# A change to a kernel

A Trainium2 kernel in Tile. Each change is traced through the code before it is run; then its result is given, and at the end why.

## The inputs

From the reference program:

~~~python
kernel_name = 'mk_decoder_preln_d1_seqx_r4_0e5453'
~~~

The reference program's inputs, by name, type and shape:

~~~text
x: float32 [8, 512, 256]
ctx_1024: float32 [8, 512, 256]
L0_attn_W_A: float32 [16, 256]
L0_attn_W_V: float32 [256, 256]
L0_attn_W_O: float32 [256, 256]
L0_attn_b_O: float32 [256]
L0_xattn_WK: float32 [256, 256]
L0_xattn_WV: float32 [256, 256]
L0_xattn_WQ: float32 [256, 256]
L0_ffn_router_w: float32 [256, 16]
L0_ffn_wg_r: float32 [16, 256, 64]
L0_ffn_wu_r: float32 [16, 256, 64]
L0_ffn_wd_r: float32 [16, 64, 256]
L0_ffn_wg_s: float32 [2, 256, 128]
L0_ffn_wu_s: float32 [2, 256, 128]
L0_ffn_wd_s: float32 [2, 128, 256]
~~~

## The kernel

This version passes the check below.

~~~python
from contextlib import ExitStack
import concourse.bass as bass
import concourse.tile as tile
from concourse import mybir
from concourse._compat import with_exitstack
from concourse.masks import make_causal_mask, make_identity
F32 = mybir.dt.float32
I32 = mybir.dt.int32
AF = mybir.ActivationFunctionType
ALU = mybir.AluOpType
AX = mybir.AxisListType
PSUM = bass.MemoryType.PSUM
DRAM = bass.MemoryType.DRAM
P = 128
B, S, D = 8, 512, 256
NT = S // P
KC = D // P
H, HD = 16, 16
NE = 16
MR = 64
NRT = NE * MR // P
NMT = NRT + 2
EPS = 1e-5
ZW = P + S
HPT = 4
MASKED = -1e30
def merged(*lists):
    at = [((i + 0.5) / len(x), n, i) for n, x in enumerate(lists) for i in range(len(x))]
    return [lists[n][i] for _, n, i in sorted(at)]
@with_exitstack
def decoder_layer(ctx: ExitStack, tc: tile.TileContext, x, ctxT, waT, wvT, woT, bo, wkT, xwv, wqT, wr, wg, wu, wd, out):
    nc = tc.nc
    const = ctx.enter_context(tc.tile_pool(name="const", bufs=1))
    sb = ctx.enter_context(tc.tile_pool(name="sb", bufs=2))
    small = ctx.enter_context(tc.tile_pool(name="small", bufs=4))
    dram = ctx.enter_context(tc.tile_pool(name="dram", bufs=2, space=DRAM))
    ps = ctx.enter_context(tc.tile_pool(name="ps", bufs=2, space=PSUM))
    st = [dict() for _ in range(B)]
    def load_x(b):
        st[b]["x"] = sb.tile([P, NT, D], F32, tag="x", bufs=4, name=f"x{b}")
        nc.sync.dma_start(out=st[b]["x"], in_=x[b].rearrange("(c p) d -> p c d", p=P))
    def load_ctx(b):
        st[b]["ctxT"] = sb.tile([P, KC, S], F32, tag="ctxT", bufs=1, name=f"ctxT{b}")
        nc.sync.dma_start(out=st[b]["ctxT"], in_=ctxT[b])
    load_x(0)
    ident = const.tile([P, P], F32, name="ident")
    make_identity(nc, ident)
    mask = const.tile([P, P], F32, name="mask")
    make_causal_mask(nc, mask, MASKED)
    power = const.tile([P, NT], F32, name="power")
    nc.gpsimd.memset(power, -0.5)
    rank_i = const.tile([P, NT, NE], I32, name="rank_i")
    nc.gpsimd.iota(rank_i, pattern=[[0, NT], [-1, NE]], base=NE, channel_multiplier=0)
    rank = const.tile([P, NT, NE], F32, name="rank")
    nc.vector.tensor_copy(rank, rank_i)
    def load(name, src, shape, tag=None):
        t = sb.tile(shape, F32, tag=tag, name=name) if tag else const.tile(shape, F32, name=name)
        nc.sync.dma_start(out=t, in_=src)
        return t
    wa_sb = load("wa_sb", waT, [P, KC, H])
    wv_sb = load("wv_sb", wvT, [P, KC, D])
    wq_sb = load("wq_sb", wqT, [P, KC, D], "qT")
    wk_sb = load("wk_sb", wkT, [P, KC, D], "v2")
    load_ctx(0)
    load_x(1)
    xwv_sb = load("xwv_sb", xwv, [P, KC, D])
    wo_sb = load("wo_sb", woT, [P, KC, D])
    bo_sb = load("bo_sb", bo.partition_broadcast(P), [P, 1, D])
    wr_sb = load("wr_sb", wr, [P, KC, NE])
    wg_sb = load("wg_sb", wg, [P, KC, NMT * P])
    wu_sb = load("wu_sb", wu, [P, KC, NMT * P])
    wd_sb = load("wd_sb", wd, [P, NMT, D])
    nc.vector.tensor_scalar_mul(wa_sb, wa_sb, HD ** -0.5)
    qk_sb = const.tile([P, KC, D], F32, name="qk_sb")
    for m in range(KC):
        pq = ps.tile([P, 512], F32, tag="mm", bufs=3, name=f"pqk{m}")
        for k in range(KC):
            nc.tensor.matmul(pq[:, :D], wq_sb[:, k, m * P:(m + 1) * P], wk_sb[:, k, :], start=(k == 0), stop=(k == KC - 1))
        nc.scalar.mul(qk_sb[:, m, :], pq[:, :D], D ** -0.5)
    vz_bufs = []
    for i in range(2):
        vz = const.tile([P, NT, H, 2 * HD], F32, name=f"vz{i}")
        nc.gpsimd.memset(vz, 0.0)
        vz_bufs.append(vz)
    def measured(src, c, stats):
        nc.vector.bn_stats(stats["bn"][:, c, :], src[:, c, :])
        nc.vector.bn_aggr(stats["mv"][:, c, :], stats["bn"][:, c, :])
    def new_stats(b, n):
        return {
            "bn": small.tile([P, NT, 6], F32, tag="bn", name=f"bn{n}_{b}"),
            "mv": small.tile([P, NT, 2], F32, tag="mv", name=f"mv{n}_{b}"),
            "rs": small.tile([P, NT], F32, tag="rs", name=f"rs{n}_{b}"),
        }
    def normed(b, src, stats, n, cs):
        lo, hi = cs[0], cs[-1] + 1
        ve = small.tile([P, NT], F32, tag="ve", name=f"ve{n}_{b}_{lo}")
        nc.vector.tensor_scalar_add(ve[:, lo:hi], stats["mv"][:, lo:hi, 1], EPS)
        nc.gpsimd.tensor_tensor(stats["rs"][:, lo:hi], ve[:, lo:hi], power[:, lo:hi], ALU.pow)
        got = []
        for c in cs:
            xn = sb.tile([P, D], F32, tag="xn", bufs=4, name=f"xn{n}_{b}_{c}")
            nc.vector.tensor_scalar(
                xn, src[:, c, :], stats["mv"][:, c, 0:1], stats["rs"][:, c:c + 1], ALU.subtract, ALU.mult
            )
            got.append(xn)
        return got
    def transposed(b, xns, dst, n, cs):
        w = len(cs) * P
        for k in range(KC):
            pt = ps.tile([P, 512], F32, tag="tr", bufs=2, name=f"pt{n}_{b}_{cs[0]}_{k}")
            for i, xn in enumerate(xns):
                nc.tensor.transpose(pt[:, i * P:(i + 1) * P], xn[:, k * P:(k + 1) * P], ident)
            to = dst[:, k, cs[0] * P:cs[0] * P + w]
            if k == 0:
                nc.scalar.copy(to, pt[:, :w])
            else:
                nc.vector.tensor_copy(to, pt[:, :w])
    def steps_front(b):
        s = st[b]
        steps = []
        def ln1(cs):
            def f():
                if cs[0] == 0:
                    s["st1"] = new_stats(b, 1)
                    s["xnT"] = sb.tile([P, KC, S], F32, tag="xT", bufs=4, name=f"xnT{b}")
                    if b + 2 < B:
                        load_x(b + 2)
                for c in cs:
                    measured(s["x"], c, s["st1"])
                s["xn1"] = normed(b, s["x"], s["st1"], 1, cs)
            return f
        def tr1(cs):
            def f():
                transposed(b, s["xn1"], s["xnT"], 1, cs)
            return f
        steps += [ln1([0, 1]), tr1([0, 1]), ln1([2, 3]), tr1([2, 3])]
        def zsoft():
            pz = ps.tile([P, 512], F32, tag="mm", bufs=3, name=f"pz{b}")
            for k in range(KC):
                nc.tensor.matmul(pz[:H, :], wa_sb[:, k, :], s["xnT"][:, k, :], start=(k == 0), stop=(k == KC - 1))
            nm = small.tile([H, 1], F32, tag="znm", name=f"znm{b}")
            nc.vector.tensor_reduce(nm, pz[:H, :], AX.X, ALU.max, negate=True)
            zp = sb.tile([H, ZW], F32, tag="zp", bufs=1, name=f"zp{b}")
            nc.gpsimd.memset(zp[:, :P], 0.0)
            zs = small.tile([H, 1], F32, tag="zs", name=f"zs{b}")
            nc.scalar.activation(zp[:, P:], pz[:H, :], AF.Exp, bias=nm, accum_out=zs)
            zr = small.tile([H, 1], F32, tag="zr", name=f"zr{b}")
            nc.vector.reciprocal(zr, zs)
            nc.vector.tensor_scalar_mul(zp[:, P:], zp[:, P:], zr)
            zd = dram.tile([H, ZW], F32, tag="zd", name=f"zd{b}")
            nc.sync.dma_start(out=zd, in_=zp)
            s["T"] = []
            for q in range(H // HPT):
                t = sb.tile([P, HPT, S], F32, tag="T", bufs=4, name=f"T{b}_{q}")
                src = bass.AP(zd.tensor, zd.offset + q * HPT * ZW + 1, [[1, P], [ZW, HPT], [1, S]])
                nc.sync.dma_start(out=t, in_=src)
                s["T"].append(t)
        steps.append(zsoft)
        def values(jp):
            def f():
                vz = vz_bufs[b % 2]
                pv = ps.tile([P, 2, D], F32, tag="mm", bufs=3, name=f"pv{b}_{jp}")
                xr = sb.tile([P, KC, 2, P], F32, tag="xr", bufs=1, name=f"xr{b}_{jp}")
                pair = s["xnT"][:, :, 2 * jp * P:2 * (jp + 1) * P]
                nc.scalar.copy(xr, pair.rearrange("p k (i t) -> p k i t", t=P)[:, :, :, ::-1])
                for i in range(2):
                    for k in range(KC):
                        nc.tensor.matmul(pv[:, i, :], xr[:, k, i, :], wv_sb[:, k, :], start=(k == 0), stop=(k == KC - 1))
                for o in range(2):
                    dst = vz[:, 2 * jp:2 * jp + 2, o::2, o * HD:(o + 1) * HD]
                    src = pv.rearrange("p i (h o d) -> p i h o d", o=2, d=HD)[:, :, :, o, :]
                    if o == 0:
                        nc.scalar.copy(dst, src)
                    else:
                        nc.vector.tensor_copy(dst, src)
            return f
        steps += [values(0), values(1)]
        def queries(m):
            def f():
                if m == 0:
                    s["qT"] = sb.tile([P, KC, S], F32, tag="qT", name=f"qT{b}")
                pq = ps.tile([P, 512], F32, tag="mm", bufs=3, name=f"pq{b}_{m}")
                for k in range(KC):
                    nc.tensor.matmul(pq, qk_sb[:, k, m * P:(m + 1) * P], s["ctxT"][:, k, :], start=(k == 0), stop=(k == KC - 1))
                nc.scalar.copy(s["qT"][:, m, :], pq)
            return f
        def context_values(jp):
            def f():
                if jp == 0:
                    s["v2"] = sb.tile([P, NT, D], F32, tag="v2", name=f"v2_{b}")
                pv = ps.tile([P, 2, D], F32, tag="mm", bufs=3, name=f"pv2_{b}_{jp}")
                for i in range(2):
                    j = 2 * jp + i
                    for k in range(KC):
                        nc.tensor.matmul(pv[:, i, :], s["ctxT"][:, k, j * P:(j + 1) * P], xwv_sb[:, k, :], start=(k == 0), stop=(k == KC - 1))
                nc.scalar.copy(s["v2"][:, 2 * jp:2 * jp + 2, :], pv)
                if jp == 1 and b + 1 < B:
                    load_ctx(b + 1)
            return f
        def bias():
            nc.gpsimd.tensor_tensor(s["x"], s["x"], bo_sb.to_broadcast([P, NT, D]), ALU.add)
        steps += [queries(0), queries(1), context_values(0), context_values(1), bias]
        return steps
    def steps_back(b):
        s = st[b]
        steps = []
        def conv(hh, jc):
            def f():
                if hh == 0 and jc == 0:
                    s["oT"] = sb.tile([P, KC, S], F32, tag="oT", bufs=1, name=f"oT{b}")
                if jc == 0:
                    s["pc"] = ps.tile([P, 512], F32, tag="mm", bufs=3, name=f"pc{b}_{hh}")
                for o in range(2):
                    for g in range(4):
                        h = 8 * hh + 2 * g + o
                        nc.tensor.matmul(
                            s["pc"][32 * g:32 * g + 32, jc * P:],
                            vz_bufs[b % 2][:, jc, h, :],
                            s["T"][h // HPT][:, h % HPT, :S - jc * P],
                            start=(jc == 0 and o == 0),
                            stop=(jc == NT - 1 and o == 1),
                        )
                if jc == NT - 1:
                    nc.scalar.copy(s["oT"][:, hh, :], s["pc"])
            return f
        steps += [conv(hh, jc) for hh in range(2) for jc in range(NT)]
        def proj(cp):
            def f():
                if cp == 0:
                    s["st2"] = new_stats(b, 2)
                    s["kT"] = sb.tile([P, KC, S], F32, tag="xT", bufs=4, name=f"kT{b}")
                po = ps.tile([P, 2, D], F32, tag="mm", bufs=3, name=f"po{b}_{cp}")
                for i in range(2):
                    c = 2 * cp + i
                    for k in range(KC):
                        nc.tensor.matmul(po[:, i, :], s["oT"][:, k, c * P:(c + 1) * P], wo_sb[:, k, :], start=(k == 0), stop=(k == KC - 1))
                xs = s["x"][:, 2 * cp:2 * cp + 2, :]
                nc.vector.tensor_tensor(xs, po, xs, ALU.add)
                for c in (2 * cp, 2 * cp + 1):
                    measured(s["x"], c, s["st2"])
                s["xn2", cp] = normed(b, s["x"], s["st2"], 2, [2 * cp, 2 * cp + 1])
            return f
        def tr2(cp):
            def f():
                transposed(b, s["xn2", cp], s["kT"], 2, [2 * cp, 2 * cp + 1])
            return f
        def scores(i):
            def f():
                w = (i + 1) * P
                pc = ps.tile([P, 512], F32, tag="mm", bufs=3, name=f"psc{b}_{i}")
                for k in range(KC):
                    nc.tensor.matmul(pc[:, :w], s["qT"][:, k, i * P:w], s["kT"][:, k, :w], start=(k == 0), stop=(k == KC - 1))
                nc.vector.tensor_tensor(pc[:, w - P:w], pc[:, w - P:w], mask, ALU.add)
                nm = small.tile([P, 1], F32, tag="nm", name=f"nm{b}_{i}")
                nc.vector.tensor_reduce(nm, pc[:, :w], AX.X, ALU.max, negate=True)
                pr = sb.tile([P, S], F32, tag="pr", name=f"pr{b}_{i}")
                sm = small.tile([P, 1], F32, tag="sm", name=f"sm{b}_{i}")
                nc.scalar.activation(pr[:, :w], pc[:, :w], AF.Exp, bias=nm, accum_out=sm)
                ri = small.tile([P, 1], F32, tag="ri", name=f"ri{b}_{i}")
                nc.vector.reciprocal(ri, sm)
                s["pr", i], s["ri", i] = pr, ri
            return f
        def probsT(i):
            def f():
                w = (i + 1) * P
                pt = ps.tile([P, 512], F32, tag="tr", bufs=2, name=f"ppt{b}_{i}")
                for j in range(i + 1):
                    nc.tensor.transpose(pt[:, j * P:(j + 1) * P], s["pr", i][:, j * P:(j + 1) * P], ident)
                s["pT", i] = sb.tile([P, S], F32, tag="pT", name=f"pT{b}_{i}")
                if i % 2 == 0:
                    nc.vector.tensor_copy(s["pT", i][:, :w], pt[:, :w])
                else:
                    nc.scalar.copy(s["pT", i][:, :w], pt[:, :w])
            return f
        def attend(i):
            def f():
                pa = ps.tile([P, 512], F32, tag="mm", bufs=3, name=f"pa{b}_{i}")
                for j in range(i + 1):
                    nc.tensor.matmul(pa[:, :D], s["pT", i][:, j * P:(j + 1) * P], s["v2"][:, j, :], start=(j == 0), stop=(j == i))
                xs = s["x"][:, i, :]
                nc.vector.scalar_tensor_tensor(xs, pa[:, :D], s["ri", i], xs, ALU.mult, ALU.add)
                if i == 0:
                    s["st3"] = new_stats(b, 3)
                    s["x2T"] = sb.tile([P, KC, S], F32, tag="xT", bufs=4, name=f"x2T{b}")
                measured(s["x"], i, s["st3"])
                if i % 2 == 1:
                    s["xn3", i // 2] = normed(b, s["x"], s["st3"], 3, [i - 1, i])
            return f
        def tr3(cp):
            def f():
                transposed(b, s["xn3", cp], s["x2T"], 3, [2 * cp, 2 * cp + 1])
            return f
        steps += [proj(0), proj(1), tr2(0), scores(0), scores(1), tr2(1), probsT(0), scores(2), probsT(1), attend(0), scores(3),
                  attend(1), probsT(2), attend(2), probsT(3), tr3(0), attend(3), tr3(1)]
        def router():
            pl = ps.tile([P, 512], F32, tag="mm", bufs=3, name=f"pl{b}")
            pl3 = pl[:, :NT * NE].rearrange("p (c e) -> p c e", e=NE)
            for c in range(NT):
                for k in range(KC):
                    nc.tensor.matmul(pl3[:, c, :], s["x2T"][:, k, c * P:(c + 1) * P], wr_sb[:, k, :], start=(k == 0), stop=(k == KC - 1))
            n = [0]
            def new(shape):
                n[0] += 1
                return small.tile(shape, F32, tag=f"r{n[0]}", bufs=1, name=f"r{n[0]}_{b}")
            def wide(t):
                return t.unsqueeze(2).to_broadcast([P, NT, NE])
            tt, red = nc.vector.tensor_tensor, nc.vector.tensor_reduce
            lm, sh, e, su, rc, pb = new([P, NT]), new([P, NT, NE]), new([P, NT, NE]), new([P, NT]), new([P, NT]), new([P, NT, NE])
            red(lm, pl3, AX.X, ALU.max)
            tt(sh, pl3, wide(lm), ALU.subtract)
            nc.scalar.activation(e, sh, AF.Exp)
            red(su, e, AX.X, ALU.add)
            nc.vector.reciprocal(rc, su)
            tt(pb, e, wide(rc), ALU.mult)
            one, top = [], []
            left = pb
            for r in range(2):
                mx, eq, fi, oh = new([P, NT]), new([P, NT, NE]), new([P, NT]), new([P, NT, NE])
                red(mx, left, AX.X, ALU.max)
                tt(eq, left, wide(mx), ALU.is_equal)
                tt(eq, eq, rank, ALU.mult)
                red(fi, eq, AX.X, ALU.max)
                tt(oh, eq, wide(fi), ALU.is_equal)
                one.append(oh)
                top.append(mx)
                if r == 0:
                    left = new([P, NT, NE])
                    nc.vector.scalar_tensor_tensor(left, oh, -2.0, pb, ALU.mult, ALU.add)
            ts = new([P, NT])
            tt(ts, top[0], top[1], ALU.add)
            nc.vector.tensor_scalar_add(ts, ts, 1e-9)
            tr = new([P, NT])
            nc.vector.reciprocal(tr, ts)
            for r in range(2):
                tt(top[r], top[r], tr, ALU.mult)
                tt(one[r], one[r], wide(top[r]), ALU.mult)
            cb = new([P, NT, NE])
            tt(cb, one[0], one[1], ALU.add)
            s["cb"] = cb
        def spread():
            pt = ps.tile([P, 512], F32, tag="tr", bufs=2, name=f"pcb{b}")
            for c in range(NT):
                nc.tensor.transpose(pt[:NE, c * P:(c + 1) * P], s["cb"][:, c, :], ident)
            cT = sb.tile([NE, S], F32, tag="cT", bufs=1, name=f"cT{b}")
            nc.scalar.copy(cT, pt[:NE, :])
            cd = dram.tile([NE, S], F32, tag="cd", name=f"cd{b}")
            nc.sync.dma_start(out=cd, in_=cT)
            s["cB"] = []
            for q in range(2):
                t = sb.tile([P, NRT // 2, S], F32, tag="cB", bufs=2, name=f"cB{b}_{q}")
                for o in range(2):
                    src = bass.AP(cd.tensor, cd.offset + (q * NE // 2 + o) * S, [[0, MR], [2 * S, NRT // 2], [1, S]])
                    nc.sync.dma_start(out=t[o * MR:(o + 1) * MR], in_=src)
                s["cB"].append(t)
        steps += [router, spread]
        return steps
    def steps_ffn(b):
        s = st[b]
        steps = []
        def hidden(mt):
            def f():
                pg = ps.tile([P, 512], F32, tag="gu", bufs=3, name=f"pg{b}_{mt}")
                pu = ps.tile([P, 512], F32, tag="gu", bufs=3, name=f"pu{b}_{mt}")
                for w, p in ((wg_sb, pg), (wu_sb, pu)):
                    for k in range(KC):
                        nc.tensor.matmul(p, w[:, k, mt * P:(mt + 1) * P], s["x2T"][:, k, :], start=(k == 0), stop=(k == KC - 1))
                t = sb.tile([P, S], F32, tag="t", name=f"t{b}_{mt}")
                nc.scalar.activation(t, pg, AF.Tanh, scale=0.5)
                nc.vector.scalar_tensor_tensor(t, t, 1.0, pg, ALU.add, ALU.mult)
                if mt < NRT:
                    nc.gpsimd.tensor_tensor(t, t, s["cB"][mt // (NRT // 2)][:, mt % (NRT // 2), :], ALU.mult)
                h = sb.tile([P, S], F32, tag="h", bufs=10, name=f"h{b}_{mt}")
                nc.vector.scalar_tensor_tensor(h, t, 0.5, pu, ALU.mult, ALU.mult)
                s["h", mt] = h
            return f
        order = [NRT, NRT + 1, *range(NRT)]
        steps += [hidden(mt) for mt in order]
        def down(c):
            def f():
                if c % 2 == 0:
                    s["pd"] = ps.tile([P, 2, D], F32, tag="gu", bufs=3, name=f"pd{b}_{c}")
                for n, mt in enumerate(order):
                    nc.tensor.matmul(s["pd"][:, c % 2, :], s["h", mt][:, c * P:(c + 1) * P], wd_sb[:, mt, :], start=(n == 0), stop=(n == NMT - 1))
                if c % 2 == 1:
                    xs = s["x"][:, c - 1:c + 1, :]
                    nc.vector.tensor_tensor(xs, s["pd"], xs, ALU.add)
                    nc.sync.dma_start(out=out[b].rearrange("(c p) d -> p c d", p=P)[:, c - 1:c + 1, :], in_=xs)
            return f
        steps += [down(c) for c in range(NT)]
        return steps
    for f in steps_front(0):
        f()
    for b in range(B):
        now = [steps_back(b)]
        if b > 0:
            now.append(steps_ffn(b - 1))
        if b + 1 < B:
            now.append(steps_front(b + 1))
        for f in merged(*now):
            f()
    for f in steps_ffn(B - 1):
        f()
_OUTS = [((B, S, D), "float32")]
def _laid_out(i):
    import numpy as np
    def rows(a):
        return a.reshape(-1, P, a.shape[-1]).transpose(1, 0, 2)
    def experts(r, s):
        return rows(np.concatenate([r.transpose(1, 0, 2).reshape(D, -1), s.transpose(1, 0, 2).reshape(D, -1)], axis=1))
    ctxT = i["ctx_1024"].reshape(B, S, KC, P).transpose(0, 3, 2, 1)
    return {
        "x": i["x"],
        "ctxT": ctxT,
        "waT": rows(i["L0_attn_W_A"].T),
        "wvT": rows(i["L0_attn_W_V"].T),
        "woT": rows(i["L0_attn_W_O"].T),
        "bo": i["L0_attn_b_O"].reshape(1, D),
        "wkT": rows(i["L0_xattn_WK"].T),
        "xwv": rows(i["L0_xattn_WV"]),
        "wqT": rows(i["L0_xattn_WQ"].T),
        "wr": rows(i["L0_ffn_router_w"]),
        "wg": experts(i["L0_ffn_wg_r"], i["L0_ffn_wg_s"]),
        "wu": experts(i["L0_ffn_wu_r"], i["L0_ffn_wu_s"]),
        "wd": rows(np.concatenate([i["L0_ffn_wd_r"].reshape(-1, D), i["L0_ffn_wd_s"].reshape(-1, D)], axis=0)),
    }
def kernel(**inputs):
    import numpy as _np
    import concourse.bacc as _bacc
    import concourse.tile as _tile
    from concourse import mybir as _mybir
    from concourse.bass_utils import run_bass_kernel_spmd as _run
    nc = _bacc.Bacc("TRN2", target_bir_lowering=False, num_devices=1)
    arrays, args = {}, []
    for name, a in _laid_out({k: _np.asarray(v) for k, v in inputs.items()}).items():
        a = _np.ascontiguousarray(a)
        arrays[f"in_{name}_dram"] = a
        args.append(nc.dram_tensor(f"in_{name}_dram", a.shape, _mybir.dt.from_np(a.dtype), kind="ExternalInput").ap())
    for i, (shape, dtype) in enumerate(_OUTS):
        dt = _mybir.dt.from_np(_np.dtype(dtype))
        args.append(nc.dram_tensor(f"out_{i}_dram", shape, dt, kind="ExternalOutput").ap())
    with _tile.TileContext(nc) as tc:
        decoder_layer(tc, *args)
    r = _run(nc, [arrays], core_ids=[0])
    return r.results[0]["out_0_dram"]
~~~

## The check

Each version is built for the chip and then run in the instruction-level simulator with its race detector on. The run must end, and the outputs must be finite and agree with the reference within bounds. A version can fail by a data race, a semaphore race, a deadlock, NaN or inf, wrong values, a read of memory that it has not written, or a refusal by the build. The simulator fills memory that was never written with NaN and refuses most reads of bytes that still belong to an earlier tile. Tile gives a tile its slot at its first write; tiles of one tag take their slots in the order in which the code first writes them, while other ready work may be reordered; a deadlock over slots is found when the kernel is built. The race detector takes semaphore waits and drains, with what follows from them, as order. Queue order serves between TensorE's matmuls and transposes, except in the row-tile case below; on another engine it does not order a compute instruction's write after an earlier compute instruction's read, whatever the distance. It also counts as data races, when nothing orders them, two engines on one PSUM bank and 32-partition quadrant, reads included; two matmuls from different row tiles of one tiling mode into one bank and quadrant; and two Pool instructions in which different Q7 cores both read or both write the same 16 partitions, the cores being counted from each operand's start partition. A wait on an engine's compute instruction covers its earlier compute instructions. Most reads of SBUF or PSUM bytes last written under another tensor's name are refused, padding included.

## Change 1, to the kernel above

~~~diff
--- before.py
+++ after.py
@@ -1,4 +1,4 @@
-from contextlib import ExitStack
+from contextlib import ExitStack, nullcontext
 import concourse.bass as bass
 import concourse.tile as tile
 from concourse import mybir
@@ -20,6 +20,14 @@
 MR = 64
 NRT = NE * MR // P
 NMT = NRT + 2
+NSH = 2
+GROUPS = ((0, 1, 2, 3), (4, 5, 6, 7))
+XW = D + 2
+FAR = float(1 << 16)
+QT = 4
+def n_tiles(g):
+    n = (len(GROUPS[g]) * S * 2 + NE * (P - 1)) // P
+    return -(-n // QT) * QT
 EPS = 1e-5
 ZW = P + S
 HPT = 4
@@ -53,6 +61,20 @@
     nc.gpsimd.iota(rank_i, pattern=[[0, NT], [-1, NE]], base=NE, channel_multiplier=0)
     rank = const.tile([P, NT, NE], F32, name="rank")
     nc.vector.tensor_copy(rank, rank_i)
+    ones = const.tile([P, P], F32, name="ones")
+    nc.gpsimd.memset(ones, 1.0)
+    before = const.tile([P, P], F32, name="before")
+    nc.gpsimd.affine_select(out=before, in_=ones, compare_op=ALU.is_gt, fill=0.0, base=0, pattern=[[1, P]], channel_multiplier=-1)
+    def counted(name, shape, pattern, channel):
+        i = const.tile(shape, I32, name=f"{name}_i")
+        nc.gpsimd.iota(i, pattern=pattern, base=0, channel_multiplier=channel)
+        f = const.tile(shape, F32, name=name)
+        nc.vector.tensor_copy(f, i)
+        return f
+    nmax = max(len(g) for g in GROUPS) * NT
+    tok = counted("tok", [P, nmax], [[P, nmax]], 1)
+    own = tok[:, 0:1]
+    expert_no = counted("expert_no", [P, NE], [[1, NE]], 0)
     def load(name, src, shape, tag=None):
         t = sb.tile(shape, F32, tag=tag, name=name) if tag else const.tile(shape, F32, name=name)
         nc.sync.dma_start(out=t, in_=src)
@@ -67,9 +89,26 @@
     wo_sb = load("wo_sb", woT, [P, KC, D])
     bo_sb = load("bo_sb", bo.partition_broadcast(P), [P, 1, D])
     wr_sb = load("wr_sb", wr, [P, KC, NE])
-    wg_sb = load("wg_sb", wg, [P, KC, NMT * P])
-    wu_sb = load("wu_sb", wu, [P, KC, NMT * P])
-    wd_sb = load("wd_sb", wd, [P, NMT, D])
+    wg_sb = load("wg_sb", wg[:, :, NRT * P:], [P, KC, NSH * P])
+    wu_sb = load("wu_sb", wu[:, :, NRT * P:], [P, KC, NSH * P])
+    wd_sb = load("wd_sb", wd[:, NRT:, :], [P, NSH, D])
+    wgu_d = dram.tile([NE, P, 2, KC, MR], F32, tag="wgu_d", bufs=1, name="wgu_d")
+    for n, w in enumerate((wg, wu)):
+        for k in range(KC):
+            nc.scalar.dma_start(out=wgu_d[:, :, n, k, :], in_=w[:, k, :NE * MR].rearrange("p (e m) -> e p m", m=MR))
+    wdn_d = dram.tile([NE, MR, D], F32, tag="wdn_d", bufs=1, name="wdn_d")
+    for o in range(2):
+        nc.scalar.dma_start(out=wdn_d.rearrange("(t o) m d -> o t m d", o=2)[o], in_=wd[o * MR:(o + 1) * MR, :NRT, :].rearrange("m t d -> t m d"))
+    grp = []
+    for g, bs in enumerate(GROUPS):
+        n = len(bs) * S
+        first = const.tile([P, NE], F32, name=f"first{g}")
+        nc.vector.tensor_scalar_mul(first, expert_no, float(n))
+        grp.append({
+            "n": n, "first": first,
+            "xg": dram.tile([NE * n, XW], F32, tag=f"xg{g}", bufs=1, name=f"xg{g}"),
+            "yg": dram.tile([2 * n, D], F32, tag=f"yg{g}", bufs=1, name=f"yg{g}"),
+        })
     nc.vector.tensor_scalar_mul(wa_sb, wa_sb, HD ** -0.5)
     qk_sb = const.tile([P, KC, D], F32, name="qk_sb")
     for m in range(KC):
@@ -91,14 +130,14 @@
             "mv": small.tile([P, NT, 2], F32, tag="mv", name=f"mv{n}_{b}"),
             "rs": small.tile([P, NT], F32, tag="rs", name=f"rs{n}_{b}"),
         }
-    def normed(b, src, stats, n, cs):
+    def normed(b, src, stats, n, cs, into=None):
         lo, hi = cs[0], cs[-1] + 1
         ve = small.tile([P, NT], F32, tag="ve", name=f"ve{n}_{b}_{lo}")
         nc.vector.tensor_scalar_add(ve[:, lo:hi], stats["mv"][:, lo:hi, 1], EPS)
         nc.gpsimd.tensor_tensor(stats["rs"][:, lo:hi], ve[:, lo:hi], power[:, lo:hi], ALU.pow)
         got = []
         for c in cs:
-            xn = sb.tile([P, D], F32, tag="xn", bufs=4, name=f"xn{n}_{b}_{c}")
+            xn = into[:, c, 2:] if into is not None else sb.tile([P, D], F32, tag="xn", bufs=4, name=f"xn{n}_{b}_{c}")
             nc.vector.tensor_scalar(
                 xn, src[:, c, :], stats["mv"][:, c, 0:1], stats["rs"][:, c:c + 1], ALU.subtract, ALU.mult
             )
@@ -281,10 +320,12 @@
                 nc.vector.scalar_tensor_tensor(xs, pa[:, :D], s["ri", i], xs, ALU.mult, ALU.add)
                 if i == 0:
                     s["st3"] = new_stats(b, 3)
+                    s["row"] = [sb.tile([P, NT, XW], F32, tag="row", bufs=4, name=f"row{b}_{r}") for r in range(2)]
                     s["x2T"] = sb.tile([P, KC, S], F32, tag="xT", bufs=4, name=f"x2T{b}")
                 measured(s["x"], i, s["st3"])
                 if i % 2 == 1:
-                    s["xn3", i // 2] = normed(b, s["x"], s["st3"], 3, [i - 1, i])
+                    s["xn3", i // 2] = normed(b, s["x"], s["st3"], 3, [i - 1, i], s["row"][0])
+                    nc.gpsimd.tensor_copy(s["row"][1][:, i - 1:i + 1, 2:], s["row"][0][:, i - 1:i + 1, 2:])
             return f
         def tr3(cp):
             def f():
@@ -332,29 +373,50 @@
             tr = new([P, NT])
             nc.vector.reciprocal(tr, ts)
             for r in range(2):
-                tt(top[r], top[r], tr, ALU.mult)
-                tt(one[r], one[r], wide(top[r]), ALU.mult)
-            cb = new([P, NT, NE])
-            tt(cb, one[0], one[1], ALU.add)
-            s["cb"] = cb
-        def spread():
-            pt = ps.tile([P, 512], F32, tag="tr", bufs=2, name=f"pcb{b}")
+                tt(s["row"][r][:, :, 1], top[r], tr, ALU.mult)
+            s["oh"] = one
+        def ranked():
+            g, bi = where[b]
+            G = grp[g]
+            tt, red = nc.vector.tensor_tensor, nc.vector.tensor_reduce
+            both = small.tile([P, NT, NE], F32, tag="both", bufs=1, name=f"both{b}")
+            tt(both, s["oh"][0], s["oh"][1], ALU.add)
+            pk = ps.tile([P, 2, NT, NE], F32, tag="mm", bufs=3, name=f"pk{b}")
+            nc.tensor.matmul(pk[:, 0], before, both, start=True, stop=True)
+            nc.tensor.matmul(pk[:, 1], ones, both, start=True, stop=True)
+            run = small.tile([P, NT + 1, NE], F32, tag="run", bufs=2, name=f"run{b}")
+            nc.vector.tensor_copy(run[:, 0], G["first"] if bi == 0 else G["run"][:, NT])
             for c in range(NT):
-                nc.tensor.transpose(pt[:NE, c * P:(c + 1) * P], s["cb"][:, c, :], ident)
-            cT = sb.tile([NE, S], F32, tag="cT", bufs=1, name=f"cT{b}")
-            nc.scalar.copy(cT, pt[:NE, :])
-            cd = dram.tile([NE, S], F32, tag="cd", name=f"cd{b}")
-            nc.sync.dma_start(out=cd, in_=cT)
-            s["cB"] = []
-            for q in range(2):
-                t = sb.tile([P, NRT // 2, S], F32, tag="cB", bufs=2, name=f"cB{b}_{q}")
-                for o in range(2):
-                    src = bass.AP(cd.tensor, cd.offset + (q * NE // 2 + o) * S, [[0, MR], [2 * S, NRT // 2], [1, S]])
-                    nc.sync.dma_start(out=t[o * MR:(o + 1) * MR], in_=src)
-                s["cB"].append(t)
-        steps += [router, spread]
+                tt(run[:, c + 1], run[:, c], pk[:, 1, c], ALU.add)
+            G["run"] = run
+            at = small.tile([P, NT, NE], F32, tag="at", bufs=1, name=f"at{b}")
+            tt(at, pk[:, 0], run[:, :NT], ALU.add)
+            place = small.tile([P, 2, NT], I32, tag="place", bufs=2, name=f"place{b}")
+            for r in range(2):
+                hit = small.tile([P, NT, NE], F32, tag="hit", bufs=2, name=f"hit{b}_{r}")
+                tt(hit, s["oh"][r], at, ALU.mult)
+                spot = small.tile([P, NT], F32, tag="spot", bufs=2, name=f"spot{b}_{r}")
+                red(spot, hit, AX.X, ALU.add)
+                nc.vector.tensor_copy(place[:, r], spot)
+                nc.vector.tensor_scalar_add(s["row"][r][:, :, 0], tok[:, bi * NT:(bi + 1) * NT], float(r * G["n"]))
+            s["place"] = place
+        def send(r):
+            def f():
+                g, bi = where[b]
+                for c in range(NT):
+                    ins = nc.gpsimd.indirect_dma_start(
+                        out=grp[g]["xg"][:, :],
+                        out_offset=bass.IndirectOffsetOnAxis(ap=s["place"][:, r, c:c + 1], axis=0),
+                        in_=s["row"][r][:, c, :],
+                        in_offset=None,
+                    ).ins
+                    if (bi, c, r) != (0, 0, 0):
+                        tc.declare_no_dep(ins, group=f"send{g}", reason="rows of different places")
+                    tc.add_to_no_dep_group(f"send{g}", ins)
+            return f
+        steps += [router, ranked, send(0), send(1)]
         return steps
-    def steps_ffn(b):
+    def steps_shared(b):
         s = st[b]
         steps = []
         def hidden(mt):
@@ -367,38 +429,196 @@
                 t = sb.tile([P, S], F32, tag="t", name=f"t{b}_{mt}")
                 nc.scalar.activation(t, pg, AF.Tanh, scale=0.5)
                 nc.vector.scalar_tensor_tensor(t, t, 1.0, pg, ALU.add, ALU.mult)
-                if mt < NRT:
-                    nc.gpsimd.tensor_tensor(t, t, s["cB"][mt // (NRT // 2)][:, mt % (NRT // 2), :], ALU.mult)
-                h = sb.tile([P, S], F32, tag="h", bufs=10, name=f"h{b}_{mt}")
+                h = sb.tile([P, S], F32, tag="h", bufs=2, name=f"h{b}_{mt}")
                 nc.vector.scalar_tensor_tensor(h, t, 0.5, pu, ALU.mult, ALU.mult)
                 s["h", mt] = h
             return f
-        order = [NRT, NRT + 1, *range(NRT)]
-        steps += [hidden(mt) for mt in order]
-        def down(c):
-            def f():
-                if c % 2 == 0:
-                    s["pd"] = ps.tile([P, 2, D], F32, tag="gu", bufs=3, name=f"pd{b}_{c}")
-                for n, mt in enumerate(order):
-                    nc.tensor.matmul(s["pd"][:, c % 2, :], s["h", mt][:, c * P:(c + 1) * P], wd_sb[:, mt, :], start=(n == 0), stop=(n == NMT - 1))
-                if c % 2 == 1:
-                    xs = s["x"][:, c - 1:c + 1, :]
-                    nc.vector.tensor_tensor(xs, s["pd"], xs, ALU.add)
-                    nc.sync.dma_start(out=out[b].rearrange("(c p) d -> p c d", p=P)[:, c - 1:c + 1, :], in_=xs)
-            return f
-        steps += [down(c) for c in range(NT)]
+        steps += [hidden(mt) for mt in range(NSH)]
+        def down(cp):
+            def f():
+                pd = ps.tile([P, 2, D], F32, tag="gu", bufs=3, name=f"pd{b}_{cp}")
+                for i in range(2):
+                    c = 2 * cp + i
+                    for mt in range(NSH):
+                        nc.tensor.matmul(pd[:, i, :], s["h", mt][:, c * P:(c + 1) * P], wd_sb[:, mt, :], start=(mt == 0), stop=(mt == NSH - 1))
+                xs = s["x"][:, 2 * cp:2 * cp + 2, :]
+                nc.vector.tensor_tensor(xs, pd, xs, ALU.add)
+                if cp == 1:
+                    s["kept"] = dram.tile([P, NT, D], F32, tag="kept", bufs=B, name=f"kept{b}")
+                    nc.sync.dma_start(out=s["kept"], in_=s["x"])
+            return f
+        steps += [down(cp) for cp in range(2)]
         return steps
+    def tiled(g):
+        G = grp[g]
+        T = n_tiles(g)
+        tt = nc.vector.tensor_tensor
+        def new(n, shape=(P, NE), dt=F32):
+            return small.tile(list(shape), dt, tag=n, bufs=1, name=f"{n}_{g}")
+        def per_tile(n, of, dt=F32):
+            w, out = new("held"), new(n, (P, 1), dt)
+            tt(w, here, of, ALU.mult)
+            nc.vector.tensor_reduce(out, w, AX.X, ALU.add)
+            return out
+        n = new("count")
+        tt(n, G["run"][:, NT], G["first"], ALU.subtract)
+        whole = new("whole", dt=I32)
+        nc.vector.tensor_scalar_add(whole, n, float(P - 1))
+        nc.vector.tensor_single_scalar(whole, whole, 7, ALU.logical_shift_right)
+        tl = new("tl")
+        nc.vector.tensor_copy(tl, whole)
+        end = new("end")
+        nc.vector.tensor_tensor_scan(end, ones[:, :NE], tl, 0.0, ALU.mult, ALU.add)
+        begin = new("begin")
+        tt(begin, end, tl, ALU.subtract)
+        here = new("here")
+        nc.vector.tensor_scalar(here, begin, own, None, ALU.is_le)
+        nc.vector.scalar_tensor_tensor(here, end, own, here, ALU.is_gt, ALU.mult)
+        past = new("past")
+        nc.vector.tensor_scalar(past, begin, own, -float(P), ALU.subtract, ALU.mult)
+        G["ex"] = const.tile([P, 1], I32, name=f"ex{g}")
+        nc.vector.tensor_copy(G["ex"], per_tile("ex", expert_no))
+        row = new("row")
+        tt(row, past, G["first"], ALU.add)
+        G["row0"] = const.tile([P, 1], I32, name=f"row0_{g}")
+        nc.vector.tensor_copy(G["row0"], per_tile("row0", row))
+        left = new("left")
+        tt(left, n, past, ALU.subtract)
+        v = per_tile("v", left)
+        dv = new("dv", (P, P))
+        nc.vector.tensor_scalar_mul(dv, ident, v)
+        pv = ps.tile([P, 512], F32, tag="mm", bufs=3, name=f"pvalid{g}")
+        nc.tensor.matmul(pv[:, :T], ones, dv[:, :T], start=True, stop=True)
+        G["pad"] = const.tile([P, T], F32, name=f"pad{g}")
+        nc.vector.tensor_scalar(G["pad"], pv[:, :T], own, FAR, ALU.is_le, ALU.mult)
+    def steps_routed(g):
+        G = grp[g]
+        steps = []
+        def fetch(q):
+            def f():
+                xs = sb.tile([P, QT, XW], F32, tag="xs", bufs=2, name=f"xs{g}_{q}")
+                wgu = sb.tile([P, QT, 2 * KC * MR], F32, tag="wgu", bufs=2, name=f"wgu{g}_{q}")
+                wdn = sb.tile([P, QT // 2, D], F32, tag="wdn", bufs=2, name=f"wdn{g}_{q}")
+                for i in range(QT):
+                    t = q * QT + i
+                    with tc.issue_after(G["sp"]) if "sp" in G else nullcontext():
+                        r0 = nc.sync.value_load(G["row0"][t:t + 1, 0:1], min_val=0, max_val=NE * G["n"] - P)
+                        e = nc.sync.value_load(G["ex"][t:t + 1, 0:1], min_val=0, max_val=NE - 1)
+                    nc.sync.dma_start(out=xs[:, i, :], in_=G["xg"][bass.ds(r0, P), :])
+                    nc.sync.dma_start(out=wgu[:, i, :], in_=wgu_d.rearrange("e p n k m -> e p (n k m)")[bass.ds(e, 1), :, :].rearrange("a p f -> (a p) f"))
+                    o = i % 2 * MR
+                    G["sp"] = nc.sync.dma_start(out=wdn[o:o + MR, i // 2, :], in_=wdn_d[bass.ds(e, 1), :, :].rearrange("a p f -> (a p) f")).ins
+                G["xs", q], G["wgu", q], G["wdn", q] = xs, wgu, wdn
+            return f
+        def turn(q):
+            def f():
+                xs = G["xs", q]
+                goes = small.tile([P, QT], F32, tag="goes", bufs=2, name=f"goes{g}_{q}")
+                nc.vector.tensor_scalar(goes, xs[:, :, 0], 0.0, FAR, ALU.max, ALU.min)
+                G["to", q] = small.tile([P, QT], I32, tag="to", bufs=3, name=f"to{g}_{q}")
+                nc.vector.tensor_tensor(G["to", q], goes, G["pad"][:, q * QT:(q + 1) * QT], ALU.add)
+                xT = sb.tile([P, KC, QT, P], F32, tag="xsT", name=f"xsT{g}_{q}")
+                for k in range(KC):
+                    pt = ps.tile([P, 512], F32, tag="tr", bufs=2, name=f"pxt{g}_{q}_{k}")
+                    for i in range(QT):
+                        nc.tensor.transpose(pt[:, i * P:(i + 1) * P], xs[:, i, 2 + k * P:2 + (k + 1) * P], ident)
+                    to = xT[:, k].rearrange("p i t -> p (i t)")
+                    if k == 0:
+                        nc.scalar.copy(to, pt)
+                    else:
+                        nc.vector.tensor_copy(to, pt)
+                G["xT", q] = xT
+            return f
+        def hidden(q):
+            def f():
+                wgu, xT = G["wgu", q], G["xT", q]
+                p = ps.tile([P, 2, QT // 2, P], F32, tag="gu", bufs=3, name=f"pgu{g}_{q}")
+                for n in range(2):
+                    for j in range(QT // 2):
+                        for k in range(KC):
+                            for o in range(2):
+                                i = 2 * j + o
+                                nc.tensor.matmul(p[o * MR:(o + 1) * MR, n, j, :], wgu[:, i, (n * KC + k) * MR:(n * KC + k + 1) * MR], xT[:, k, i, :], start=(k == 0), stop=(k == KC - 1))
+                t = sb.tile([P, QT // 2, P], F32, tag="rt", name=f"rt{g}_{q}")
+                nc.scalar.activation(t, p[:, 0], AF.Tanh, scale=0.5)
+                nc.vector.scalar_tensor_tensor(t, t, 1.0, p[:, 0], ALU.add, ALU.mult)
+                h = sb.tile([P, QT // 2, P], F32, tag="rh", name=f"rh{g}_{q}")
+                nc.vector.scalar_tensor_tensor(h, t, 0.5, p[:, 1], ALU.mult, ALU.mult)
+                G["h", q] = h
+            return f
+        def down(q):
+            def f():
+                h, wdn = G["h", q], G["wdn", q]
+                py = [ps.tile([P, QT // 2, D], F32, tag="gu", bufs=3, name=f"py{g}_{q}_{o}") for o in range(2)]
+                for j in range(QT // 2):
+                    for o in range(2):
+                        nc.tensor.matmul(py[o][:, j, :], h[o * MR:(o + 1) * MR, j, :], wdn[o * MR:(o + 1) * MR, j, :], start=True, stop=True)
+                for o in range(2):
+                    for j in range(QT // 2):
+                        i = 2 * j + o
+                        y = sb.tile([P, D], F32, tag="y", bufs=5, name=f"y{g}_{q}_{i}")
+                        w = G["xs", q][:, i, 1:2]
+                        if j == 0:
+                            nc.scalar.mul(y, py[o][:, j, :], w)
+                        else:
+                            nc.vector.tensor_scalar_mul(y, py[o][:, j, :], w)
+                        ins = nc.gpsimd.indirect_dma_start(
+                            out=G["yg"][:, :],
+                            out_offset=bass.IndirectOffsetOnAxis(ap=G["to", q][:, i:i + 1], axis=0),
+                            in_=y,
+                            in_offset=None,
+                            bounds_check=2 * G["n"] - 1,
+                            oob_is_err=False,
+                        ).ins
+                        if (q, o, j) != (0, 0, 0):
+                            tc.declare_no_dep(ins, group=f"take{g}", reason="rows of different tokens")
+                        tc.add_to_no_dep_group(f"take{g}", ins)
+            return f
+        nq = n_tiles(g) // QT
+        steps += [lambda: tiled(g), fetch(0), fetch(1)]
+        for q in range(nq):
+            steps += [turn(q), hidden(q), down(q)]
+            if q + 2 < nq:
+                steps.append(fetch(q + 2))
+        return steps
+    def steps_join(g):
+        G = grp[g]
+        steps = []
+        def join(bi):
+            def f():
+                b = GROUPS[g][bi]
+                x = sb.tile([P, NT, D], F32, tag="x", bufs=4, name=f"xj{b}")
+                nc.sync.dma_start(out=x, in_=st[b]["kept"])
+                y = sb.tile([P, 2, NT, D], F32, tag="T", bufs=4, name=f"yj{b}")
+                for r in range(2):
+                    rows = r * G["n"] + bi * S
+                    nc.sync.dma_start(out=y[:, r], in_=G["yg"][rows:rows + S, :].rearrange("(c p) d -> p c d", p=P))
+                nc.gpsimd.tensor_tensor(x, x, y[:, 0], ALU.add)
+                nc.vector.tensor_tensor(x, x, y[:, 1], ALU.add)
+                nc.sync.dma_start(out=out[b].rearrange("(c p) d -> p c d", p=P), in_=x)
+            return f
+        steps += [join(bi) for bi in range(len(GROUPS[g]))]
+        return steps
+    where = {b: (g, i) for g, bs in enumerate(GROUPS) for i, b in enumerate(bs)}
+    routed = steps_routed(0)
+    cuts = [0, len(routed) // 3, 2 * len(routed) // 3, len(routed)]
     for f in steps_front(0):
         f()
     for b in range(B):
         now = [steps_back(b)]
         if b > 0:
-            now.append(steps_ffn(b - 1))
+            now.append(steps_shared(b - 1))
         if b + 1 < B:
             now.append(steps_front(b + 1))
+        if b >= 5:
+            now.append(routed[cuts[b - 5]:cuts[b - 4]])
         for f in merged(*now):
             f()
-    for f in steps_ffn(B - 1):
+    for f in steps_shared(B - 1):
+        f()
+    for f in merged(steps_routed(1), steps_join(0)):
+        f()
+    for f in steps_join(1):
         f()
 _OUTS = [((B, S, D), "float32")]
 def _laid_out(i):
~~~

### Trace

1. Hunks in order.
- Imports and constants: `NSH = 2`, `GROUPS`, `XW = 258`, `FAR = 65536`, `QT = 4`, `n_tiles`.
- Const tiles `ones`, `before`, `tok` [128,16], `own`, `expert_no`.
- Weight loads shrink to the shared experts. New DRAM tiles `wgu_d`, `wdn_d`, `xg{g}` [32768,258], `yg{g}` [4096,256]; `first{g}`.
- `normed` gains `into`; `attend` allocates two `row` tiles (bufs=4) and fills columns 2:.
- `router` writes column 1 of `row`; `spread` gives way to `ranked` (PSUM `pk`, tag "mm") and `send` (scatter into `xg`).
- `steps_shared`: "h" bufs=2, DRAM `kept`.
- `tiled`, `fetch`, `turn`, `hidden`, `down`, `join`: tags "xs", "wgu", "wdn", "xsT", "tr", "gu", "y", "x", "T".
- Driver: `routed` in thirds for b = 5, 6, 7.

2. Who writes `xg`? Only `send`, at rows `place`. With n = 2048, `first[e] = 2048·e`. `before[p,j]` is 1 where j − p > 0, so `pk[:,0]` counts earlier tokens of the chunk per expert and `pk[:,1]` holds chunk totals. `run` chains them across chunks and batches. Expert e fills rows 2048e to 2048e + count_e − 1. A group writes 2·2048 = 4096 rows of 32768, all distinct, which fits the `declare_no_dep` group. No line clears `xg`, so 28672 rows stay unwritten and hold the simulator's NaN fill.

3. Who reads `xg`? `fetch` does `dma_start(out=xs[:, i, :], in_=G["xg"][bass.ds(r0, P), :])`, always 128 rows. `n_tiles` = (4096 + 16·127)//128 = 6128//128 = 47, rounded up to 48, so nq = 12. `tl` = ceil(count/128); tile t of expert e starts at 2048e + 128(t − begin_e). With count_0 = 250, tl = 2: tile 0 reads rows 0–127, tile 1 reads rows 128–255, and rows 250–255 were never written. Any count that is not a multiple of 128 does this, and the router's counts depend on the data. The sum of `tl` is at most 47, so tile 47 is always spare: `here` is 0, row0 = 0, ex = 0, and it rereads rows 0–127. So `xs` receives NaN rows in partitions beyond the count.

4. Does the index survive those rows? `goes = min(max(xs[:,:,0], 0), FAR)`, then `pad` is added. `v` = count − past; the matmul `ones, dv[:, :T]` broadcasts it, giving `pv[p,t] = v_t`. `pad` = FAR where v_t ≤ p. For tile 1 above, v = 122, so partitions 122–127 get FAR. If max drops the NaN, `to` = 65536 > `bounds_check` = 4095 and the row is skipped. If max passes the NaN on, `to` is a cast of NaN. The Trainium skill does not say how max treats NaN. For spare tiles v = 0, all partitions get FAR plus a valid index below 4096, all skipped.

5. Does the NaN data stay out of the compute? In `turn`, `transpose(pt[:, i*P:(i+1)*P], xs[:, i, 2+k*P:...], ident)` takes all 128 partitions, with no masking line before it. The Trainium skill, "TensorE: Matmul & The Clock Gate", describes a transpose as a matmul in transpose mode of the data with an identity operand. NaN therefore enters TensorE and lands in `pt`. Taken as pure movement, it fills columns 122–127 of `xT[:, k, 1, :]`. Taken as a product over partitions, NaN·0 spoils every column of that tile. `hidden` then uses `xT[:, k, i, :]` as moving operand, so `p` has NaN in at least those token columns, and `activation(t, p[:, 0], AF.Tanh)` reads them. `down` puts them in rows of `py` and `y`, scaled by `w`, also NaN there. On the milder reading the NaN rows are dropped at the scatter; on the other, valid rows of `yg` and then `out` are NaN. On both, NaN exists on the way, from the first partial tile of group 0, in whichever order engines run.

6. Legality in `tiled`. `tensor_single_scalar(whole, whole, 7, logical_shift_right)` works on I32, in and out. `tensor_scalar_add(whole, n, 127.0)` casts exact integers below 2^24. The scan computes end = 1·state + tl, an inclusive sum, both inputs from partition 0. `per_tile` reads `here` after its two writes. Tags `row` in `small` and `row` in `sb` lie in different pools. Bounds: max row0 = 30720 + 1920 = 32640 = `NE * n - P`, matching `max_val`.

7. PSUM. Tags unchanged: mm 3 + tr 2 + gu 3 = 8 banks. `pk` is 2·4·16·4 = 512 B; `p` is 2·2·128·4 = 2048 B; each `py` is 2·256·4 = 2048 B. The second `start=True` on `pk` clears bits only and writes other columns. In routed `hidden`, o = 0 writes partitions 0–63 and o = 1 partitions 64–127; the Trainium skill, "PSUM — Partial Sum Buffer", states groups in different quadrants of a bank are independent, and each (n, j) group ends before the next starts. Row tiles in `down` go to separate `py[o]` tiles, hence separate banks.

8. Slots. "gu" at b = 5–7: shared `pg`, `pu`, `pd`, routed `p` and two `py` are each written and read within one step, at most two live. "xs", "wgu", "wdn" with bufs=2: `fetch(q+2)` follows `down(q)`, the last reader. "row": two per batch, released by `send`. "x": `load_x(b+2)` needs x(b−2), stored to `kept` one iteration earlier. "T" `yj` is 8 KiB, equal to the existing size. `fetch` shares the sync queue with `zd` and `T` loads, but its waits concern earlier-traced work; no cycle appears in the printed order.

9. SBUF per partition. Removed: wg, wu 2·8 KiB, wd 8 KiB, cB 16 KiB, h 16 KiB, cT 2 KiB = 58 KiB. Added: row 16512 B, xs 8256 B, wgu 8192, wdn 4096, xsT 8192, rt and rh 4096, y 5120, const and small about 5 KiB, near 58 KiB. The net change is close to zero; the margin of the earlier version is not formed here, so a small risk of refusal remains.

10. Remaining reads. All 258 columns of `row` are written before `send` (column 0 in `ranked`, 1 in `router`, 2: in `attend`). `G["run"]` for group 0 is b = 3's tile, bufs=2; run5 takes its slot in late `ranked(5)`, after `tiled(0)` at the head of `routed`, so it is read in time. Each `yg` row r·2048 + token is written once by a valid row, and `join` reads 512 rows per r. The Pool copy into `row[1]` keeps partitions aligned from 0. `value_load` register use is limited by `issue_after`.

11. Weighing. The certain finding is steps 3 and 5: unwritten `xg` rows are loaded and pass through transpose, matmul and Tanh as NaN on every schedule. The load from DRAM could itself be reported as a read of unwritten memory, but the stated behaviour is a NaN fill, so NaN in compute is expected first. A build refusal over space or registers is possible, and a pass needs both the index clamp and the transpose to contain the NaN with no check on intermediates. The forecast is NaN on the way.

Verdict before the run: it produces NaN or inf (chance of passing: 27 in 100).

### Result

The version produced NaN or inf.

~~~text
NonfiniteError: xg0_135 has 4902 nan elements, 14.84375%
~~~

## Trying a fix

Steps 3 and 5 found this fault. The message's 4902 elements are 19 rows of `XW` = 258, and 14.84375% is 19 of 128 rows: a partial tile of `xg0`, read by `fetch`. Every row needs a finite value before the sends.

~~~diff
--- before.py
+++ after.py
@@ -110,4 +110,7 @@
             "yg": dram.tile([2 * n, D], F32, tag=f"yg{g}", bufs=1, name=f"yg{g}"),
         })
+        flat = grp[g]["xg"].rearrange("(p r) w -> p (r w)", p=P).rearrange("p (i c f) -> i p c f", i=6, f=P)
+        for i in range(6):
+            nc.scalar.dma_start(out=flat[i], in_=ones.unsqueeze(1).to_broadcast([P, NE * n * XW // (6 * P * P), P]))
     nc.vector.tensor_scalar_mul(wa_sb, wa_sb, HD ** -0.5)
     qk_sb = const.tile([P, KC, D], F32, name="qk_sb")
~~~

Six DMAs per group put 1.0 into all 32768 rows; each takes 86 runs of 128 per partition from `ones`, so SBUF does not grow. Padding rows then stay finite, and `pad` lifts their targets to at least 65536, which the bounds check drops. The risks are the broadcast source and an order between fill and the later sends lost through `declare_no_dep`. A pass is more likely than not. Chance of passing: 70 in 100.

The patched version passed the check.

The run confirms that finite rows under the sends clear the failure; the patched version was not run on a chip. It cures the fault, since the padding is now written before it is loaded. The cause's "Every row needs a finite value" is too wide: only rows inside a loaded window do. Sends to a group now wait for its fill of 32768 rows, 4096 of which are overwritten.

## Why change 1 failed

The rule that decides: memory never written holds NaN, as the check says, and a DMA that loads such rows as float32 fails the run, as the message shows, whatever `pad` and `bounds_check` drop later. Before the change no rows were scattered: `cB` was loaded from `cd`, which one DMA had written whole. Harm on a chip is unsettled: stale rows are meant to be dropped, which depends on how max and the transpose treat non-finite bytes.

The trace in hindsight. Steps 2 and 3 decided it. Steps 5 and 11 placed the NaN in transpose, matmul and Tanh; the message names the DRAM source, so the load likely stopped the run earlier. That settles step 11's doubt: the DRAM read is reported as NaN, not as unwritten memory. The build passed, closing the space and register doubts. The patched version does not settle step 4's max question: its padding is finite, so max meets no NaN there.

False: step 8, "stored to `kept` one iteration earlier". `load_x(b + 2)` sits in `steps_front(b)`, which runs in the same loop pass as `steps_shared(b - 2)`, and that pass stores x(b−2) to `kept` later in code order; the load waits for the slot, and no harm follows. Step 4's "valid index below 4096" for spare tiles holds only where expert 0 has at least 128 rows.

To carry over. When a change scatters a data-dependent number of rows into a DRAM tile and reads it back in windows of fixed size, check that the rows past each count, and those behind spare tiles, are written first; masking at the later scatter does not cover the load.
